# A change to a kernel

A Trainium2 kernel in raw Bass. Each change is traced through the code before it is run; then its result is given, and at the end why.

## The inputs

The reference program's inputs, by name, type and shape:

~~~text
L0_attn_x: float32 [8, 256, 128]
L0_attn_W_q: float32 [128, 128]
L0_attn_W_k: float32 [128, 128]
L0_attn_W_v: float32 [128, 128]
L0_attn_W_o: float32 [128, 128]
L0_ffn_gate_w: float32 [8, 128]
L0_ffn_shared_gate: float32 [256, 128]
L0_ffn_shared_up: float32 [256, 128]
L0_ffn_shared_down: float32 [128, 256]
L0_ffn_r_gate: float32 [8, 256, 128]
L0_ffn_r_up: float32 [8, 256, 128]
L0_ffn_r_down: float32 [8, 128, 256]
~~~

## The kernel

This version passes the check below. Parts that the changes do not touch are left out, as marked.

~~~python
from contextlib import ExitStack
import concourse.bass as bass
from concourse import mybir
from concourse.alu_op_type import AluOpType as ALU
import numpy as np
ACT = mybir.ActivationFunctionType
AX = mybir.AxisListType
F32 = mybir.dt.float32
BF16 = mybir.dt.bfloat16
I32 = mybir.dt.int32
U32 = mybir.dt.uint32
P = 128
D = 128
B, L = 8, 256
H, DH = 16, 8
F = 256
E = 8
N = B * L
TILES = N // P
CHUNK = 4
CHUNKS = TILES // CHUNK
SLOT_TILES = TILES + E - 1
FIRST = (4, 12)
# ... lines 24 to 29 stand in the diff
PIECES = [(0, 2), (2, 4), (4, 8), (8, 12), (12, 14), (14, TILES)]
LOAD_OF = [k for k, (j0, j1) in enumerate(LOADS) for j in range(j0, j1)]
ROW = D + 1
EPS = 1e-5
KROWS = 64
MCOL = 6 * DH
QUADS = H // 4
def build(nc, x_in, wqkv_in, wo_in, wgate_in, shgu_in, shdn_in, rgu_in, rdn_in, tab_in, tabb_in, out):
    ctx = ExitStack()
    with ctx:
        def sb(name, shape, dt):
            return ctx.enter_context(nc.sbuf_tensor(name, shape, dt))
        def sem(name):
            return ctx.enter_context(nc.semaphore(name))
        def sems(name, n):
            return [sem(f"{name}{i}") for i in range(n)]
        x = sb("x", [P, TILES, D], F32)
        wqkv = sb("wqkv", [D, 3 * D], F32)
        wo = sb("wo", [D, D], F32)
        wgate = sb("wgate", [D, E], F32)
        shgu = sb("shgu", [D, 2 * F], F32)
        shdn = sb("shdn", [P, 2, D], F32)
        rgu = sb("rgu", [D, E * 2 * F], F32)
# ... lines 53 to 65 left out
        tile_row = tab[:, o:o + SLOT_TILES]
        o += SLOT_TILES
# ... lines 68 to 97 left out
        ended = sb("ended", [1, SLOT_TILES, 3 * E], F32)
        expertf = sb("expertf", [1, SLOT_TILES], F32)
        expert = sb("expert", [1, SLOT_TILES], I32)
        xs = sb("xs", [P, TILES, ROW], F32)
        sgate = sb("sgate", [P, 2, 512], F32)
        sh = sb("sh", [P, 2, 2, 512], F32)
        xg = sb("xg", [P, SLOT_TILES, ROW], F32)
        spare = sb("spare", [P, SLOT_TILES], I32)
# ... lines 106 to 109 left out
        ys = sb("ys", [P, SLOT_TILES, D], F32)
        yg = xs[:, :, 0:D]
        xs_dram = nc.dram_tensor("xs_sorted", (SLOT_TILES * P, ROW), F32, kind="Internal").ap()
        xs_slots = xs_dram.rearrange("(j p) d -> p j d", p=P)
        y_dram = nc.dram_tensor("y_by_token", (N + SLOT_TILES * P, D), F32, kind="Internal").ap()
        stats2 = sb("stats2", [P, 2, 6], F32)
        meanvar2 = sb("meanvar2", [P, 2, 2, 2], F32)
        rstd2 = sb("rstd2", [P, 2, 2], F32)
        xn2 = sb("xn2", [P, 2, 2, D], F32)
        xnT2 = sb("xnT2", [D, 2, L], F32)
        rc = sb("rc", [P, 2, 2 * D], F32)
        rs = sb("rs", [P, 2, 2 * D], F32)
        rot = sb("rot", [P, 2, 2 * D], F32)
        rem = sb("rem", [P, 2, 2 * D], F32)
        parts = [sb(f"parts{u}", [P, 2, 2, H, KROWS], BF16) for u in range(2)]
        qT = [sb(f"qT{u}", [P, H // 2, L], BF16) for u in range(2)]
        kT = [sb(f"kT{u}", [P, H // 2, 2, L], BF16) for u in range(2)]
        vstage = sb("vstage", [P, 2, 2, D], F32)
        vx = [sb(f"vx{u}", [P, 2, H, 32], F32) for u in range(2)]
        negmax = sb("negmax", [P, 2, 2, H], F32)
        mrem = sb("mrem", [P, 2, H // 2], F32)
        probs = sb("probs", [P, 8, 2 * L], F32)
        pvs = sb("pvs", [P, 2, L], F32)
        rden = sb("rden", [P, 16, 2], F32)
        oatt = sb("oatt", [P, 2, D], F32)
# ... lines 135 to 141 stand in the diff
        def logits_of(n, b):
            s = STEP[n][b]
            return logits_bank[n][b][:, 0:(s.stop - s.start) * E]
        def turned_bank(n, c):
            return bank[2 * n + c % 2]
        x_loaded = sems("x_loaded", CHUNKS)
        gate_loaded = sem("gate_loaded")
        tab_loaded, shw_loaded, rw_loaded, aw_loaded = (sem(n) for n in ("tab_loaded", "shw_loaded", "rw_loaded", "aw_loaded"))
        consts_set, slots_set, slots_cleared = sem("consts_set"), sem("slots_set"), sem("slots_cleared")
        ln_stats, ln_rstd, xn_ready = sem("ln_stats"), sem("ln_rstd"), sem("xn_ready")
        xT_filled, xT_copied = sem("xT_filled"), sem("xT_copied")
        lg_filled = sem("lg_filled")
        top_ready, tanh_ready, score_ready, onehot_ready = (sem(n) for n in ("top_ready", "tanh_ready", "score_ready", "onehot_ready"))
        rank_filled, slot_ready = sem("rank_filled"), sem("slot_ready")
        xs_ready, scattered = sems("xs_ready", 2), sems("scattered", 2)
        expert_ready = sem("expert_ready")
        sg_filled, su_filled, ssilu, sh_ready, sy_filled, sy_added = (sem(n) for n in ("sg_filled", "su_filled", "ssilu", "sh_ready", "sy_filled", "sy_added"))
        xg_loaded = sems("xg_loaded", len(LOADS))
        gT_filled, gT_copied, gu_filled, rsilu, rh_ready = (sem(n) for n in ("gT_filled", "gT_copied", "gu_filled", "rsilu", "rh_ready"))
        hT_filled, hT_copied, ry_filled, ys_ready = (sem(n) for n in ("hT_filled", "hT_copied", "ry_filled", "ys_ready"))
        y_scattered, y_loaded = sems("y_scattered", 2), sems("y_loaded", len(PIECES))
        ffn_added, out_stored = sem("ffn_added"), sem("out_stored")
        dve_step, pool_step = sem("dve_step"), sem("pool_step")
        uses = ["qa", "ka", "qkv0", "qkv1", "back", "mb", "qb", "kb", "oT", "wo", "ma", "xT"]
        lag = dict(qa=1, ka=1, qkv0=2, qkv1=2, back=-1, mb=0, qb=1, kb=1, oT=-1, wo=-1, ma=1, xT=3)
        filled = {n: sem("filled_" + n) for n in uses}
        emptied = {n: sem("emptied_" + n) for n in uses}
        a_stats, a_rstd, a_xn = sem("a_stats"), sem("a_rstd"), sem("a_xn")
        roped, rotated, part1, rem_ready, part2, part3, vx_ready = (sem(n) for n in ("roped", "rotated", "part1", "rem_ready", "part2", "part3", "vx_ready"))
        s_filled, s_reduced, m_split = sem("s_filled"), sem("s_reduced"), sem("m_split")
# ... lines 172 to 178 stand in the diff
            def note(self, ins):
                ins.then_inc(self.s, 1)
                self.n += 1
            def link(self, ins):
                ins.then_inc(self.s, 1)
                self.n += 1
                self.eng.wait_ge(self.s, self.n)
        HH = H // 2
        AHEAD = 4
        class Turn:
            def __init__(self, i):
                self.i, self.u, self.v = i, i % 2, 1 - i % 2
                has = lambda k: 0 <= i + k < B
                self.e, self.m, self.pr, self.nx, self.nx2, self.f = (has(k) for k in (0, 1, 2, 3, 4, -1))
            def unit(self, n):
                k = n + H - HH + AHEAD
                b, half, k = (self.i + k // H, k % H // HH, k % HH)
                return (b, half, k) if 0 <= b < B else None
            def early(self, late):
                c = self.i - late - (B - CHUNKS)
                return c if 0 <= c < CHUNKS - 1 else None
        def st_bank(i, h):
            return (H * i + h) % 3
        def attention(turn, i0=-2):
            for i in range(i0, B + 1):
                turn(Turn(i))
        def routed(turn):
            for j in range(-1, SLOT_TILES + 1):
                turn(j, j % 2, lambda d, j=j: 0 <= j + d < SLOT_TILES)
        block = ctx.enter_context(nc.Block())
        @block.sync
        def _(sp):
            xv = x_in.rearrange("p (c i d) -> c p i d", i=CHUNK, d=D)
            sp.dma_start(x[:, 0:CHUNK, :], xv[0]).then_inc(x_loaded[0], 16)
            sp.dma_start(x[:, CHUNK:2 * CHUNK, :], xv[1]).then_inc(x_loaded[1], 16)
            sp.dma_start(tab[:], tab_in).then_inc(tab_loaded, 16)
            sp.dma_start(tabb[:], tabb_in).then_inc(tab_loaded, 16)
            sp.dma_start(wgate[:], wgate_in).then_inc(gate_loaded, 16)
            for c in range(2, CHUNKS):
                sp.dma_start(x[:, c * CHUNK:(c + 1) * CHUNK, :], xv[c]).then_inc(x_loaded[c], 16)
# ... lines 219 to 225 stand in the diff
            sp.dma_start(wo[:], wo_in).then_inc(aw_loaded, 16)
            for n in range(2):
                for k, (j0, j1) in enumerate(LOADS):
                    if k == 0:
                        sp.wait_ge(scattered[0], 16 * sum(FIRST[:n + 1]))
                    if j0 == (0, SURE)[n]:
                        sp.wait_ge(scattered[1], 16 * sum(TILES - f for f in FIRST[:n + 1]))
                    sp.dma_start(xg[:, j0:j1, :], xs_slots[:, j0:j1, :]).then_inc(xg_loaded[k], 16)
                if n == 0:
                    for k in range(len(LOADS)):
                        sp.wait_ge(xg_loaded[k], 16)
                    sp.dma_start(xs_slots[:, :, D:ROW].bitcast(I32), spare[:].unsqueeze(2), allow_slow_non_contiguous=True).then_inc(slots_cleared, 16)
                yv = y_dram[0:N, :].rearrange("(p i) d -> p i d", i=TILES)
                for k, (i0, i1) in enumerate(PIECES):
                    if i0 == 0:
                        sp.wait_ge(y_scattered[0], 16 * sum(HOME[:n + 1]))
                    if i0 == FIRST[n]:
                        sp.wait_ge(y_scattered[1], 16 * sum(SLOT_TILES - h for h in HOME[:n + 1]))
                    sp.dma_start(yg[:, i0:i1, :], yv[:, i0:i1, :]).then_inc(y_loaded[k], 16)
            ov = out.rearrange("p (i d) -> p i d", d=D)
            for i0, i1 in PIECES:
                sp.wait_ge(ffn_added, TILES + i1)
                sp.dma_start(ov[:, i0:i1, :], x[:, i0:i1, :]).then_inc(out_stored, 16)
            sp.wait_ge(out_stored, 16 * len(PIECES))
        @block.gpsimd
        def _(pool):
            g = nc.gpsimd
            st = Steps(pool, pool_step)
            g.memset(neghalf[:], -0.5).then_inc(consts_set, 1)
            pool.wait_ge(consts_set, 1)
            def ffn_rstd(n, c):
                pool.wait_ge(ln_stats, n * CHUNKS + c + 1)
                s = slice(c * CHUNK, (c + 1) * CHUNK)
                st.link(g.tensor_scalar_add(rstd[:, s], meanvar[:, s, 1], EPS))
                g.tensor_tensor(rstd[:, s], rstd[:, s], neghalf[:, s], ALU.pow).then_inc(ln_rstd, 1)
            def scatter(n, b, tiles):
                pool.wait_ge(slot_ready, 2 * n + b + 1)
                pool.wait_ge(slots_cleared, 16 * (n + 1))
                first = STEP[n][b].start
                done = sum(STEP[m][b].stop - STEP[m][b].start for m in range(n))
                for i in tiles:
                    pool.wait_ge(xs_ready[b], done + i - first + 1)
                    g.indirect_dma_start(
                        xs_dram, bass.IndirectOffsetOnAxis(ap=slot[:, i:i + 1], axis=0), xs[:, i, :], None,
                        bounds_check=SLOT_TILES * P - 1, oob_is_err=False).then_inc(scattered[b], 16)
            def scatter_results(n):
                for j in range(SLOT_TILES):
                    pool.wait_ge(xg_loaded[LOAD_OF[j]], 16 * (n + 1))
                    pool.wait_ge(ys_ready, n * SLOT_TILES + j + 1)
                    g.indirect_dma_start(
                        y_dram, bass.IndirectOffsetOnAxis(ap=xg[:, j, D:ROW].bitcast(U32), axis=0), ys[:, j, :], None,
                        bounds_check=N + SLOT_TILES * P - 1, oob_is_err=False).then_inc(y_scattered[int(j >= HOME[n])], 16)
# ... lines 278 to 284 stand in the diff
            scatter(0, 1, range(FIRST[0], TILES))
            pool.wait_ge(fills_set, 4)
            for u in range(2):
                v5 = vx[u][:].rearrange("p t (f s g) c -> p (t f) s g c", f=2, s=2)
                for s_ in range(2):
                    g.memset(v5[:, :, s_, :, 16 + s_:17 + s_], 1.0).then_inc(consts_set, 1)
                g.memset(parts[u][:, :, 1, :, MCOL:MCOL + 3], 1.0).then_inc(consts_set, 1)
            def turn(T, piece=None):
                i, u, v = T.i, T.u, T.v
                def split_max(b, half):
                    w, h0 = b % 2, half * HH
                    if b == 0:
                        pool.wait_ge(m_split, 1)
                    pool.wait_ge(s_reduced, H * b + HH * half + HH)
                    m = negmax[:, w, :, h0:h0 + HH]
                    mc = [parts[w][:, :, 0, h0:h0 + HH, MCOL + k] for k in range(3)]
                    st.link(g.tensor_copy(mc[0], m))
                    st.link(g.tensor_tensor(mrem[:], m, mc[0], ALU.subtract))
                    st.link(g.tensor_copy(mc[1], mrem[:]))
                    g.tensor_tensor(mc[2], mrem[:], mc[1], ALU.subtract).then_inc(m_split, 1)
                def clear_max_parts():
                    pool.wait_ge(filled["mb"], i + 1)
                    g.memset(parts[u][:, :, 0, :, MCOL:MCOL + 3], 0.0)
                def rotate(t):
                    pool.wait_ge(roped, 2 * (i + 2) + t + 1)
                    g.tensor_tensor(rot[:, t, :], rc[:, t, :], rs[:, t, :], ALU.add).then_inc(rotated, 1)
# ... lines 311 to 379 left out
            ffn_rstd(1, CHUNKS - 1)
# ... lines 381 to 384 left out
        def _(act):
            a = nc.scalar
            def copy_chunk(n, c):
                act.wait_ge(xT_filled, n * CHUNKS + c + 1)
# ... lines 389 to 392 left out
            def scale(n, b, tiles):
                act.wait_ge(score_ready, 2 * n + b + 1)
                for i in tiles:
                    a.activation(xs[:, i, 0:D], xn[:, i, :], ACT.Copy, scale=score[:, i:i + 1]).then_inc(xs_ready[b], 1)
            def ffn(n):
                def silu(c):
                    act.wait_ge(sg_filled, n * CHUNKS + c + 1)
                    if n * CHUNKS + c:
                        act.wait_ge(sh_ready, n * CHUNKS + c)
                    for k in range(2):
                        ins = a.activation(sgate[:, k, :], gate_bank[k][:], ACT.Silu)
# ... lines 404 to 417 left out
                else:
# ... lines 419 to 421 left out
                    copy_chunk(n, CHUNKS - 1)
# ... lines 423 to 426 left out
                r = n * SLOT_TILES
# ... lines 428 to 448 left out
            def attention_turn(T, piece=None):
# ... lines 450 to 455 left out
                def copy_keys(half, k):
# ... lines 457 to 459 left out
                    ins = a.copy(kT[v][64 * k:64 * k + 64, 4 * half:4 * half + 4, k, :], src[64 * k:64 * k + 64])
                    if k:
                        ins.then_inc(emptied[name], 1)
                    elif i == -1 and half == 0:
                        ins.then_inc(keys_half, 1)
# ... lines 465 to 520 left out
            act.wait_ge(consts_set, 1)
# ... lines 522 to 532 left out
        def _(dve):
            v_ = nc.vector
            st = Steps(dve, dve_step)
            def normalise(o_, x_, mv, r_):
                return v_.tensor_scalar(o_, x_, mv, r_, ALU.subtract, ALU.mult)
            def moments(n, c):
# ... lines 539 to 542 left out
                for i in range(c * CHUNK, (c + 1) * CHUNK):
                    ins = v_.bn_stats(stats[:, i, :], x[:, i, :])
                st.link(ins)
                for i in range(c * CHUNK, (c + 1) * CHUNK):
                    ins = v_.bn_aggr(meanvar[:, i, :], stats[:, i, :])
                ins.then_inc(ln_stats, 1)
            def normalise_chunk(n, c):
                dve.wait_ge(ln_rstd, n * CHUNKS + c + 1)
                for i in range(c * CHUNK, (c + 1) * CHUNK):
                    ins = normalise(xn[:, i, :], x[:, i, :], meanvar[:, i, 0:1], rstd[:, i:i + 1])
                    ins.then_inc(xn_ready, 1)
            def copy_chunk(n, c):
                dve.wait_ge(xT_filled, n * CHUNKS + c + 1)
                v_.tensor_copy(xnT[:, c * 512:(c + 1) * 512], turned_bank(n, c)[:]).then_inc(xT_copied, 1)
            def choose(n, b):
# ... lines 558 to 566 left out
                st.link(v_.tensor_tensor(is_top[:, s, :], is_top[:, s, :], em8, ALU.mult))
# ... lines 568 to 570 left out
            def weigh(n, b):
                s = STEP[n][b]
                dve.wait_ge(tanh_ready, 2 * n + b + 1)
                v_.tensor_scalar(score[:, s], tanh_half[:, s], 0.5, 0.5, ALU.mult, ALU.add).then_inc(score_ready, 1)
            def place_pages(n, b):
# ... lines 576 to 579 left out
                if b == 0:
                    count = ranks[:, FIRST[n], :].unsqueeze(1).unsqueeze(3).to_broadcast([P, 2, E, 16])
                    st.link(v_.tensor_tensor(over[:], count, limits.unsqueeze(2).to_broadcast([P, 2, E, 16]), ALU.is_ge))
                    st.link(v_.tensor_reduce(pages[:, 1:3, :], over[:], AX.X, ALU.add))
                    st.note(v_.tensor_tensor(moved[:, 0, :, E:2 * E], pages_to_start[:, :, E:2 * E], by_e(pages[:, 1, :], E), ALU.mult))
                    st.link(v_.tensor_tensor(moved[:, 1], pages_to_start, by_e(flat(pages[:, 1:3, :]), 2 * E), ALU.mult))
                    st.link(v_.tensor_reduce(starts[:, 1:3, :], moved[:], AX.X, ALU.add))
                    st.note(v_.scalar_tensor_tensor(out=limit[:, 1:3, :], in0=pages[:, 1:3, :], scalar=float(P), in1=starts[:, 1:3, :], op0=ALU.mult, op1=ALU.add))
                else:
                    count = ranks[:, TILES, :].unsqueeze(2).to_broadcast([P, E, 16])
                    st.link(v_.tensor_tensor(over[:, 0], count, limits[:, 1, :].unsqueeze(1).to_broadcast([P, E, 16]), ALU.is_ge))
                    st.link(v_.tensor_reduce(pages[:, 3, :], over[:, 0], AX.X, ALU.add))
                    st.link(v_.tensor_tensor(moved[:, 1], pages_to_start, by_e(flat(pages[:, 2:4, :]), 2 * E), ALU.mult))
                    st.link(v_.tensor_reduce(starts[:, 3, :], moved[:, 1], AX.X, ALU.add))
                    st.note(v_.scalar_tensor_tensor(out=limit[:, 3, :], in0=pages[:, 3, :], scalar=float(P), in1=starts[:, 3, :], op0=ALU.mult, op1=ALU.add))
                lo = 1 + b
                st.link(v_.tensor_tensor(further[:], starts[:, lo + 1, :], starts[:, lo, :], ALU.subtract))
            def place_rows(n, b):
# ... lines 598 to 602 left out
                st.link(v_.tensor_tensor(slot8[:, s, :], ranks[:, s, :], by_tile(starts[:, lo, :]), ALU.add))
                st.link(v_.tensor_tensor(past[:, s, :], slot8[:, s, :], by_tile(limit[:, lo, :]), ALU.is_ge))
                st.link(v_.tensor_tensor(past[:, s, :], past[:, s, :], by_tile(further[:]), ALU.mult))
                st.link(v_.tensor_tensor(slot8[:, s, :], slot8[:, s, :], past[:, s, :], ALU.add))
                st.link(v_.tensor_tensor(slot8[:, s, :], slot8[:, s, :], onehot[:, s, :], ALU.mult))
                st.link(v_.tensor_reduce(slotf[:, s], slot8[:, s, :], AX.X, ALU.add))
# ... lines 609 to 612 left out
            def find_experts(n):
                st.link(v_.tensor_tensor(ended[:], flat_limit.unsqueeze(1).to_broadcast([1, SLOT_TILES, 3 * E]),
                                         tile_row[0:1, :].unsqueeze(2).to_broadcast([1, SLOT_TILES, 3 * E]), ALU.is_le))
                st.link(v_.tensor_reduce(expertf[:], ended[:], AX.X, ALU.add))
                st.link(v_.tensor_copy(expert[:], expertf[:]))
                v_.tensor_scalar(expert[:], expert[:], E - 1, None, ALU.bitwise_and).then_inc(expert_ready, 1)
            def make_slots():
                dve.wait_ge(tab_loaded, 32)
                v_.tensor_copy(xg[:, :, D].bitcast(I32), spare_no).then_inc(slots_set, 1)
                v_.tensor_copy(spare[:], spare_no)
                v_.tensor_copy(xs[:, :, D].bitcast(I32), token_no)
            flat_limit = limit[0:1, 1:4, :].rearrange("p s e -> p (s e)")
            def ffn(n):
                def shared_hidden(c):
                    k0 = n * CHUNKS + c
                    dve.wait_ge(ssilu, 2 * k0 + 2)
                    if k0 >= 2:
                        dve.wait_ge(sy_filled, k0 - 1)
                    for k in range(2):
                        dve.wait_ge(su_filled, 2 * k0 + k + 1)
                        ins = v_.tensor_tensor(sh[:, c % 2, k, :], sgate[:, k, :], up_bank[k][:], ALU.mult)
                    ins.then_inc(sh_ready, 1)
                def shared_add(c):
# ... lines 636 to 642 stand in the diff
                    make_slots()
                    moments(n, 2)
                    normalise_chunk(n, 1)
                    moments(n, 3)
                    choose(n, 0)
                    normalise_chunk(n, 2)
                    weigh(n, 0)
                    normalise_chunk(n, 3)
                    place(n, 0)
                    choose(n, 1)
                    weigh(n, 1)
                    place(n, 1)
                    shared_hidden(0)
                    shared_hidden(1)
                    shared_add(0)
                else:
                    moments(n, CHUNKS - 1)
                    shared_hidden(0)
                    normalise_chunk(n, CHUNKS - 1)
                    shared_hidden(1)
                    shared_add(0)
                    choose(n, 1)
# ... lines 665 to 677 stand in the diff
                        dve.wait_ge(rsilu, r + j + 2)
                        if r + j >= 1:
                            dve.wait_ge(hT_filled, r + j)
                        v_.tensor_tensor(rh[:, 1 - u, :], rsg[:, 1 - u, :], gu_bank[1 - u][:, F:2 * F], ALU.mult).then_inc(rh_ready, 1)
                    if has(-1):
                        dve.wait_ge(ry_filled, r + j)
                        v_.tensor_copy(ys[:, j - 1, :], ry_bank[:, 0:D]).then_inc(ys_ready, 1)
                    if n == 0:
                        beside_routed(j)
# ... lines 687 to 697 stand in the diff
            def turn(T, piece=None):
                i, u, v = T.i, T.u, T.v
                def copy_queries(name):
                    w, seq = (u, i) if name == "mb" else (v, i + 1)
                    h0 = 0 if name[1] == "a" else 4
                    dve.wait_ge(filled[name], seq + 1)
                    bk = stbank[2] if (i, name) == (-1, "ma") else work[uses.index(name) % 2]
                    v_.tensor_copy(qT[w][:, h0:h0 + 4, :].rearrange("p r s -> p (r s)"), bk[:].bitcast(BF16)).then_inc(emptied[name], 1)
                def maxima(b, half, k):
                    w, h0 = b % 2, half * HH
                    dve.wait_ge(s_filled, H * b + HH * half + k + 1)
                    pair, t = k // 2, k % 2
                    v_.tensor_reduce(negmax[:, w, t, h0 + 2 * pair:h0 + 2 * pair + 2], sbank[k % 2][:].rearrange("p (a s) -> p a s", a=2),
                                     AX.X, ALU.max, negate=True).then_inc(s_reduced, 1)
                def rope(t):
                    name = f"qkv{t}"
                    dve.wait_ge(filled[name], i + 3)
                    if i >= -1:
                        dve.wait_ge(rotated, 2 * (i + 1) + t + 1)
                    bk = stbank[t] if i == -1 else work[uses.index(name) % 2]
                    qk = bk[:, 0:2 * D]
                    heads = lambda a_: a_.rearrange("p (h d) -> p h d", d=DH)
                    pairs = lambda a_: a_.rearrange("p (h r two) -> p h r two", r=DH // 2, two=2)
                    sn = sin[:, t, :].rearrange("p (r two) -> p r two", two=2)
                    v_.tensor_tensor(heads(rc[:, t, :]), heads(qk), cos[:, t, :].unsqueeze(1).to_broadcast([P, 2 * H, DH]), ALU.mult)
                    for odd in range(2):
                        ins = v_.tensor_tensor(pairs(rs[:, t, :])[:, :, :, odd], pairs(qk)[:, :, :, 1 - odd],
                                               sn[:, :, odd].unsqueeze(1).to_broadcast([P, 2 * H, DH // 2]), ALU.mult)
# ... lines 726 to 739 left out
                def divide():
# ... lines 741 to 746 left out
                    for k in range(2):
                        ins = v_.tensor_tensor(ov[:, :, k], bk[:, :, :, k * DH:(k + 1) * DH],
                                               rv[:, :, :, k].unsqueeze(3).to_broadcast([P, 4, 4, DH]), ALU.mult)
# ... lines 750 to 755 left out
                def add_attention():
                    dve.wait_ge(filled["wo"], i)
                    v_.tensor_tensor(tile(2 * (i - 1), 2), work[uses.index("wo") % 2][:, 0:L], tile(2 * (i - 1), 2), ALU.add).then_inc(emptied["wo"], 1)
# ... lines 759 to 772 left out
                def rotate(t):
                    dve.wait_ge(roped, t + 1)
                    v_.tensor_tensor(rot[:, t, :], rc[:, t, :], rs[:, t, :], ALU.add).then_inc(rotated, 1)
# ... lines 776 to 810 left out
                def copy_keys():
                    dve.wait_ge(filled["ka"], 1)
                    src = work[uses.index("ka") % 2][:].bitcast(BF16).rearrange("p (r s) -> p r s", r=4)
                    v_.tensor_copy(kT[0][64:128, 0:4, 1, :], src[64:128]).then_inc(emptied["ka"], 1)
# ... lines 815 to 874 left out
                if j == 15:
                    turn(Turn(-3), "rows")
                if j == 16:
                    turn(Turn(-2), "rows")
                if j == 17:
                    turn(Turn(-3), "normalise")
                if j == 18:
                    turn(Turn(-3), "turned")
                    turn(Turn(-2), "normalise")
                if j == 20:
                    turn(Turn(-2), "rotate 0")
                if j == 21:
                    turn(Turn(-2), "rotate 1")
            v_.memset(zero[:], 0.0).then_inc(zero_set, 1)
            st.note(v_.memset(moved[:, 0, :, 0:E], 0.0))
            st.link(v_.memset(xg[:], 0.0))
            moments(0, 0)
            ffn(0)
            attention(turn)
            ffn(1)
        @block.tensor
        def _(pe):
# ... lines 897 to 902 stand in the diff
                    pe.wait_ge(xT_copied, n * CHUNKS + c - 1)
                for i in range(CHUNK):
                    ins = t_.transpose(turned_bank(n, c)[:, i * P:(i + 1) * P], xn[:, c * CHUNK + i, :], ident)
                ins.then_inc(xT_filled, 1)
            def logits(n, c):
                if n == 0 and c == 0:
                    pe.wait_ge(gate_loaded, 16)
                pe.wait_ge(xT_copied, n * CHUNKS + c + 1)
                b = int(c * CHUNK >= FIRST[n])
                for i in range(c * CHUNK, (c + 1) * CHUNK):
                    at = (i - STEP[n][b].start) * E
                    ins = mm(logits_of(n, b)[:, at:at + E], xnT[:, i * P:(i + 1) * P], wgate[:])
                if (c + 1) * CHUNK == STEP[n][b].stop:
                    ins.then_inc(lg_filled, 1)
            def count(n, b):
                pe.wait_ge(onehot_ready, 2 * n + b + 1)
                if b:
                    pe.wait_ge(slot_ready, 2 * n + 1)
                oh = onehotb[:]
                s = STEP[n][b]
                mm(rank[:, s.start * E:s.stop * E], upper, oh[:, s, :].rearrange("p i e -> p (i e)"), start=(b == 0), stop=False, skip_group_check=True)
                for i in range(s.start, s.stop):
                    w = TILES - i
                    ins = mm(rank[:, (i + 1) * E:].rearrange("p (i e) -> p i e", e=E), onesb,
                             oh[:, i:i + 1, :].to_broadcast([P, w, E]), start=False, stop=(i == s.stop - 1), skip_group_check=True)
                ins.then_inc(rank_filled, 1)
            def shared_gate(n, c, halves=range(2)):
                k0 = n * CHUNKS + c
                if k0:
                    pe.wait_ge(ssilu, 2 * k0)
                for k in halves:
                    ins = mm(gate_bank[k][:], shgu[:, k * P:(k + 1) * P], xnT[:, c * 512:(c + 1) * 512])
                if k:
                    ins.then_inc(sg_filled, 1)
            def shared_up(n, c):
                k0 = n * CHUNKS + c
                if k0:
# ... lines 940 to 955 stand in the diff
                    if j < 2 or LOAD_OF[j] != LOAD_OF[j - 1]:
                        pe.wait_ge(xg_loaded[LOAD_OF[j]], 16 * (n + 1))
                    if r + j >= 2:
                        pe.wait_ge(gT_copied, r + j - 1)
                    t_.transpose(gT_bank[j % 2][:, 0:P], xg[:, j, 0:D], ident).then_inc(gT_filled, 1)
# ... lines 961 to 971 stand in the diff
                    pe.wait_ge(shw_loaded, 32)
                    shared_gate(n, 0, [0])
                    count(n, 1)
                    shared_gate(n, 0, [1])
                    shared_up(n, 0)
                    shared_gate(n, 1)
                    shared_up(n, 1)
                    shared_down(n, 0)
                    shared_gate(n, 2)
                else:
                    pe.wait_ge(emptied["wo"], B)
                    shared_gate(n, 1)
                    shared_up(n, 1)
                    turn_chunk(n, CHUNKS - 1)
                    shared_down(n, 0)
                    logits(n, CHUNKS - 1)
                    shared_gate(n, 2)
                    count(n, 1)
                shared_up(n, 2)
# ... lines 991 to 1005 stand in the diff
                    if has(1):
# ... lines 1007 to 1022 stand in the diff
                        if r + j >= 2:
                            pe.wait_ge(ys_ready, r + j - 1)
                        for k in range(2):
                            ins = mm(ry_bank[:, 0:D], rhT[:, v, k, :], rdn[:, bass.ds(experts[j - 1] * (2 * D) + k * D, D)], start=(k == 0), stop=(k == 1))
                        ins.then_inc(ry_filled, 1)
                    if n == 0 and j == 18:
                        pe.wait_ge(sy_added, CHUNKS)
                        attention_turn(Turn(-3), "rows")
                    if n == 0 and j == 19:
                        pe.wait_ge(aw_loaded, 32)
                        attention_turn(Turn(-2), "project")
                    if n == 0 and j == 22:
                        attention_turn(Turn(-2), "rows")
                if n == 0:
                    turn_g(0)
                    turn_g(1)
                routed(turn)
            def attention_turn(T, piece=None):
                i, u, v = T.i, T.u, T.v
                def work_bank(name):
                    if (i, name) == (-1, "ma"):
                        return stbank[2]
# ... lines 1045 to 1049 left out
                    if i == -1:
                        before_, seq = {"qa": ("qkv0", 0), "ka": ("xT", 1), "qb": ("qa", 0), "kb": ("ka", 0)}[name]
                        pe.wait_ge(emptied[before_], seq + 1)
                        if before_ == "ka":
                            pe.wait_ge(keys_half, 1)
# ... lines 1055 to 1063 left out
                def turn_parts(name):
# ... lines 1065 to 1067 left out
                    for pair in range(4):
                        for t in range(2):
                            h = h0 + 2 * pair
                            at = (2 * pair + t) * P
                            ins = t_.transpose(to[:, at:at + P], parts[w][:, t, q, h:h + 2, :].rearrange("p a c -> p (a c)"), identb)
                    ins.then_inc(filled[name], 1)
                def scores(b, half, k):
                    w, h0, at = b % 2, half * HH // 2, H * b + HH * half + k
                    if k == 0:
                        for name in (("qa", "ka"), ("qb", "kb"))[half]:
                            pe.wait_ge(emptied[name], b + 1)
                        if b == 0 and half == 0:
                            pe.wait_ge(keys_half, 1)
# ... lines 1081 to 1083 left out
                    mm(sbank[k % 2][:], qT[w][:, h0 + pair, t * P:(t + 1) * P],
                       kT[w][:, h0 + pair, :, :].rearrange("p a s -> p (a s)")).then_inc(s_filled, 1)
                def scores_t(h):
# ... lines 1087 to 1092 left out
                    for k in range(2):
                        ins = mm(stbank[st_bank(i, h)][:, k * L:(k + 1) * L], kT[u][:, h // 2, h % 2, k * P:(k + 1) * P], qT[u][:, h // 2, :])
                    ins.then_inc(st_filled, 1)
                def values(b, k):
# ... lines 1097 to 1102 left out
                    for c in range(2):
                        for g in range(4):
                            h = 4 * k + g
                            ins = mm(pvbank[32 * g:32 * g + 32, f_ * L:(f_ + 1) * L], vx[b % 2][:, c, h, :],
                                     probs[:, h % 8, c * L:(c + 1) * L], start=(s2 == 0 and c == 0), stop=(s2 == 1 and c == 1))
                    ins.then_inc(pv_done, 1)
                def project(t):
# ... lines 1110 to 1112 left out
                    mm(w[:, 0:3 * D], xnT2[:, u, t * P:(t + 1) * P], wqkv[:]).then_inc(filled[f"qkv{t}"], 1)
                def turn_back():
                    w = work_bank("back")
                    pe.wait_ge(pv_copied, i)
                    for c in range(4):
                        ins = t_.transpose(w[:, c * P:(c + 1) * P], pvs[:, c % 2, (c // 2) * P:(c // 2 + 1) * P], ident)
                    ins.then_inc(filled["back"], 1)
                def turn_out():
                    w = work_bank("oT")
                    pe.wait_ge(emptied["back"], i)
                    for t in range(2):
                        ins = t_.transpose(w[:, t * P:(t + 1) * P], oatt[:, t, :], ident)
                    ins.then_inc(filled["oT"], 1)
                def project_out():
                    w = work_bank("wo")
                    pe.wait_ge(emptied["oT"], i)
                    for t in range(2):
                        ins = mm(w[:, t * P:(t + 1) * P], oT[:, t * P:(t + 1) * P], wo[:])
                    ins.then_inc(filled["wo"], 1)
                def turn_normalised():
                    w = work_bank("xT")
                    pe.wait_ge(a_xn, 2 * (i + 3) + 2)
                    for t in range(2):
                        ins = t_.transpose(w[:, t * P:(t + 1) * P], xn2[:, v, t, :], ident)
# ... lines 1137 to 1149 left out
                for n in range(H):
# ... lines 1151 to 1162 left out
                    if i == B - 1 and n == 14:
                        count(1, 0)
# ... lines 1165 to 1183 left out
                        project(1)
                    if n == 5 and T.f:
                        turn_back()
                    if n == 5 and T.e:
                        pe.wait_ge(m_split, 2 * i + 2)
                        turn_parts("mb")
                    if n == 6 and T.e:
                        values(i, 0)
                    if n == (5 if i == -1 else 7) and T.m:
                        turn_parts("qb")
                    if n == (5 if i == -1 else 8) and T.m:
                        turn_parts("kb")
                    if n == 9 and T.f:
                        turn_out()
                    if n == 10 and T.e:
                        values(i, 1)
                    if n == 12 and T.f:
                        project_out()
                    if n == (11 if i == -1 else 14) and T.m:
                        pe.wait_ge(m_split, 2 * (i + 1) + 1)
                        turn_parts("ma")
                    if n == 14 and T.nx and i >= 0:
                        turn_normalised()
# ... lines 1207 to 1217 stand in the diff
    f = np.float32
    freqs = np.exp((-np.log(10000.0)).astype(f) * np.arange(0, DH, 2, dtype=f) / f(DH)).astype(f)
    angle = (np.arange(L, dtype=f)[:, None] * freqs).astype(f)
    by_tile = lambda a: a.reshape(2, P, DH).transpose(1, 0, 2).reshape(P, 2 * DH)
    cos = by_tile(np.repeat(np.cos(angle), 2, axis=1))
    sin = by_tile(np.stack([-np.sin(angle), np.sin(angle)], axis=-1))
    row = lambda a: np.tile(np.asarray(a, f).reshape(1, -1), (P, 1))
    ones = np.ones((E, E))
    tab = np.concatenate([np.eye(P, dtype=f), cos, sin, row([np.arange(1, 17) * P, np.arange(16) * P + 1]),
                          row(P * np.concatenate([np.triu(ones, 1), np.tril(ones, -1)], axis=1)), row(np.arange(E) - E),
                          row(np.arange(SLOT_TILES) * P), np.arange(N, dtype=f).reshape(P, TILES), N + np.arange(SLOT_TILES * P, dtype=f).reshape(-1, P).T], axis=1)
    tabb = np.concatenate([np.eye(P), np.triu(np.ones((P, P)), 1), np.ones((P, P))], axis=1)
    return np.ascontiguousarray(tab, f), tabb
def kernel(L0_attn_x, L0_attn_W_q, L0_attn_W_k, L0_attn_W_v, L0_attn_W_o, L0_ffn_gate_w, L0_ffn_shared_gate,
           L0_ffn_shared_up, L0_ffn_shared_down, L0_ffn_r_gate, L0_ffn_r_up, L0_ffn_r_down):
    import ml_dtypes
    import concourse.bacc as bacc
    from concourse.bass_utils import run_bass_kernel_spmd as run
    tab, tabb = tables()
    cols = lambda *a: np.concatenate([np.transpose(w) for w in a], axis=1)
    two = np.concatenate([np.transpose(L0_ffn_r_gate, (2, 0, 1)), np.transpose(L0_ffn_r_up, (2, 0, 1))], axis=2)
    arrays = {
        "x": np.reshape(np.transpose(np.reshape(L0_attn_x, (TILES, P, D)), (1, 0, 2)), (P, TILES * D)),
# ... lines 1241 to 1244 left out
        "shdn": np.transpose(np.reshape(np.transpose(L0_ffn_shared_down), (2, P, D)), (1, 0, 2)),
# ... lines 1246 to 1257 left out
~~~

## The check

Each version is built for the chip and then run in the instruction-level simulator with its race detector on. The run must end, and the outputs must be finite and agree with the reference within bounds. A version can fail by a data race, a semaphore race, a deadlock, NaN or inf, wrong values, a read of memory that it has not written, or a refusal by the build. The simulator fills memory that was never written with NaN and refuses most reads of bytes that still belong to an earlier tile. The race detector takes semaphore waits and drains, with what follows from them, as order. Queue order serves between TensorE's matmuls and transposes, except in the row-tile case below; on another engine it does not order a compute instruction's write after an earlier compute instruction's read, whatever the distance. It also counts as data races, when nothing orders them, two engines on one PSUM bank and 32-partition quadrant, reads included; two matmuls from different row tiles of one tiling mode into one bank and quadrant; and two Pool instructions in which different Q7 cores both read or both write the same 16 partitions, the cores being counted from each operand's start partition. A wait on an engine's compute instruction covers its earlier compute instructions. Most reads of SBUF or PSUM bytes last written under another tensor's name are refused, padding included.

## Change 1, to the kernel above

~~~diff
--- before.py
+++ after.py
@@ -24,6 +24,7 @@
 STEP = [(slice(0, f), slice(f, TILES)) for f in FIRST]
 BEFORE_RSTD = 3
 HELD = 4
+IDLE_PRODUCTS = 16
 SURE = FIRST[1] - (E - 1)
 LOADS = [(0, 2), (2, SURE), (SURE, 8), (8, 12), (12, 16), (16, 20), (20, SLOT_TILES)]
 HOME = [f + E - 1 for f in FIRST]
@@ -135,7 +136,7 @@
         oT = sb("oT", [D, L], F32)
         bank = [ctx.enter_context(nc.psum_tensor(f"bank{i}", [P, 512], F32)) for i in range(8)]
         work, sbank, stbank, pvbank = bank[0:2], bank[2:4], bank[4:7], bank[7]
-        gate_bank, up_bank, down_bank, rank_bank = bank[4:6], bank[6:8], bank[1], bank[2]
+        gate_bank, up_bank, down_bank, rank_bank = bank[4:6], bank[6:8], (bank[1], bank[0]), bank[2]
         gT_bank, gu_bank, hT_bank, ry_bank = bank[4:6], bank[6:8], bank[3], bank[2]
         logits_bank = ((bank[3], bank[7]), (bank[3], bank[0]))
         rank = rank_bank[:, 0:(TILES + 1) * E]
@@ -172,7 +173,7 @@
         st_filled, exp_done, pv_done, pv_copied = sem("st_filled"), sem("exp_done"), sem("pv_done"), sem("pv_copied")
         o_ready = sem("o_ready")
         zero_set, fills_set = sem("zero_set"), sem("fills_set")
-        keys_half = sem("keys_half")
+        keys_half, keys_cleared = sem("keys_half"), sem("keys_cleared")
         class Steps:
             def __init__(self, eng, s):
                 self.eng, self.s, self.n = eng, s, 0
@@ -219,7 +220,7 @@
             sp.dma_start(shgu[:], shgu_in).then_inc(shw_loaded, 16)
             sp.dma_start(shdn[:], shdn_in).then_inc(shw_loaded, 16)
             sp.wait_ge(slots_set, 1)
-            sp.dma_start(xs_slots, xg[:]).then_inc(slots_cleared, 16)
+            sp.dma_start(xs_dram.rearrange("(p j) d -> p j d", j=SLOT_TILES), xg[:]).then_inc(slots_cleared, 16)
             sp.dma_start(rgu[:], rgu_in).then_inc(rw_loaded, 16)
             sp.dma_start(rdn[:], rdn_in).then_inc(rw_loaded, 16)
             sp.dma_start(wqkv[:], wqkv_in).then_inc(aw_loaded, 16)
@@ -278,7 +279,7 @@
                     if n == 0:
                         beside_routed(j)
             for u in range(2):
-                g.memset(kT[u][:].bitcast(F32), 0.0).then_inc(consts_set, 1)
+                g.memset(kT[u][:].bitcast(F32), 0.0).then_inc(keys_cleared, 1)
             for c in range(CHUNKS):
                 ffn_rstd(0, c)
             scatter(0, 0, range(FIRST[0]))
@@ -636,7 +637,7 @@
                     dve.wait_ge(sy_filled, n * CHUNKS + c + 1)
                     s = slice(c * CHUNK, (c + 1) * CHUNK)
                     xc = x[:, s, :].rearrange("p i d -> p (i d)")
-                    v_.scalar_tensor_tensor(out=xc, in0=down_bank[:], scalar=0.5, in1=xc, op0=ALU.mult, op1=ALU.add).then_inc(sy_added, 1)
+                    v_.scalar_tensor_tensor(out=xc, in0=down_bank[c % 2][:], scalar=0.5, in1=xc, op0=ALU.mult, op1=ALU.add).then_inc(sy_added, 1)
                 if n == 0:
                     moments(n, 1)
                     normalise_chunk(n, 0)
@@ -665,13 +666,14 @@
                     weigh(n, 1)
                     place_pages(n, 1)
                 shared_hidden(2)
+                find_experts(n)
                 if n:
                     place_rows(n, 1)
                 shared_add(1)
-                find_experts(n)
                 shared_hidden(3)
-                shared_add(2)
-                shared_add(3)
+                if n == 0:
+                    shared_add(2)
+                    shared_add(3)
                 r = n * SLOT_TILES
                 def turn(j, u, has):
                     if has(1):
@@ -687,11 +689,15 @@
                 routed(turn)
                 if n:
                     for k in range(len(PIECES)):
+                        if PIECES[k][0] in (8, 12):
+                            shared_add(PIECES[k][0] // CHUNK)
                         add_experts(n, k)
             def add_experts(n, k):
                 i0, i1 = PIECES[k]
                 if i0 == 0:
-                    dve.wait_ge(sy_added, CHUNKS * (n + 1))
+                    dve.wait_ge(sy_added, CHUNKS * n + (CHUNKS, 2)[n])
+                if n and i0 in (8, 12):
+                    dve.wait_ge(sy_added, CHUNKS * n + i0 // CHUNK + 1)
                 dve.wait_ge(y_loaded[k], 16 * (n + 1))
                 v_.scalar_tensor_tensor(out=x[:, i0:i1, :], in0=yg[:, i0:i1, :], scalar=0.5, in1=x[:, i0:i1, :],
                                         op0=ALU.mult, op1=ALU.add).then_inc(ffn_added, i1 - i0)
@@ -897,6 +903,10 @@
             t_ = nc.tensor
             def mm(o_, l, r, start=True, stop=True, **k):
                 return t_.matmul(o_, l, r, start=start, stop=stop, **k)
+            def idle_products(count):
+                zeros = kT[0][:, 0, :, :].rearrange("p a s -> p (a s)")
+                for k in range(count):
+                    mm(bank[6][:], zeros[:, 0:P], zeros)
             def turn_chunk(n, c):
                 pe.wait_ge(xn_ready, (n * CHUNKS + c + 1) * CHUNK)
                 if c >= 2:
@@ -940,16 +950,18 @@
                     pe.wait_ge(sh_ready, k0)
                 for k in range(2):
                     mm(up_bank[k][:], shgu[:, F + k * P:F + (k + 1) * P], xnT[:, c * 512:(c + 1) * 512]).then_inc(su_filled, 1)
-            def shared_down(n, c):
+            def shared_down(n, c, tiles=range(CHUNK)):
                 k0 = n * CHUNKS + c
-                pe.wait_ge(sh_ready, k0 + 1)
-                if k0:
-                    pe.wait_ge(sy_added, k0)
-                for i in range(CHUNK):
+                if tiles[0] == 0:
+                    pe.wait_ge(sh_ready, k0 + 1)
+                    if c >= 2:
+                        pe.wait_ge(sy_added, k0 - 1)
+                for i in tiles:
                     for k in range(2):
-                        ins = mm(down_bank[:, i * P:(i + 1) * P], sh[:, c % 2, k, i * P:(i + 1) * P], shdn[:, k, :],
+                        ins = mm(down_bank[c % 2][:, i * P:(i + 1) * P], sh[:, c % 2, k, i * P:(i + 1) * P], shdn[:, k, :],
                                  start=(k == 0), stop=(k == 1))
-                ins.then_inc(sy_filled, 1)
+                if tiles[-1] == CHUNK - 1:
+                    ins.then_inc(sy_filled, 1)
             def ffn(n):
                 r = n * SLOT_TILES
                 def turn_g(j):
@@ -961,11 +973,15 @@
                 if n == 0:
                     pe.wait_ge(tab_loaded, 32)
                     turn_chunk(n, 0)
+                    idle_products(3)
                     logits(n, 0)
                     turn_chunk(n, 1)
+                    idle_products(3)
                     logits(n, 1)
                     count(n, 0)
+                    idle_products(1)
                     turn_chunk(n, 2)
+                    idle_products(2)
                     turn_chunk(n, 3)
                     logits(n, 2)
                     logits(n, 3)
@@ -991,15 +1007,16 @@
                 shared_down(n, 1)
                 shared_gate(n, 3)
                 shared_up(n, 3)
-                shared_down(n, 2)
+                pe.wait_ge(expert_ready, n + 1)
+                pe.load(expert_regs, expert[0:1, :])
+                experts = [t_.snap(r_, min_val=0, max_val=E - 1) for r_ in expert_regs]
                 if n:
                     pe.wait_ge(ssilu, 2 * CHUNKS * (n + 1))
                     turn_g(0)
                     turn_g(1)
-                pe.wait_ge(expert_ready, n + 1)
-                pe.load(expert_regs, expert[0:1, :])
-                experts = [t_.snap(r_, min_val=0, max_val=E - 1) for r_ in expert_regs]
-                shared_down(n, 3)
+                else:
+                    shared_down(n, 2)
+                    shared_down(n, 3)
                 if n == 0:
                     pe.wait_ge(rw_loaded, 32)
                 def turn(j, u, has):
@@ -1007,16 +1024,22 @@
                         pe.wait_ge(gT_copied, r + j + 2)
                         if r + j >= 1:
                             pe.wait_ge(rh_ready, r + j)
+                        if n and j == -1:
+                            pe.wait_ge(sh_ready, CHUNKS * (n + 1))
                         mm(gu_bank[1 - u][:], xgT[:, 1 - u, :], rgu[:, bass.ds(experts[j + 1] * (2 * F), 2 * F)]).then_inc(gu_filled, 1)
                     if has(3):
                         turn_g(j + 3)
                     if has(0):
+                        if n and j == SLOT_TILES - 1:
+                            shared_down(n, 2, range(0, 2))
                         pe.wait_ge(rh_ready, r + j + 1)
                         if r + j >= 1:
                             pe.wait_ge(hT_copied, r + j)
                         for k in range(2):
                             ins = t_.transpose(hT_bank[:, k * P:(k + 1) * P], rh[:, u, k * P:(k + 1) * P], ident)
                         ins.then_inc(hT_filled, 1)
+                    if n and j == SLOT_TILES:
+                        shared_down(n, 2, range(2, 3))
                     if has(-1):
                         v = 1 - u
                         pe.wait_ge(hT_copied, r + j)
@@ -1207,11 +1230,15 @@
                     if n == 15 and T.e:
                         values(i, 2)
             expert_regs = [pe.alloc_register(f"expert{k}") for k in range(SLOT_TILES)]
+            pe.wait_ge(keys_cleared, 1)
+            idle_products(IDLE_PRODUCTS)
             ffn(0)
             for s_ in (gT_copied, rh_ready, hT_copied, ys_ready):
                 pe.wait_ge(s_, SLOT_TILES)
             attention(attention_turn)
             ffn(1)
+            shared_down(1, 2, range(3, CHUNK))
+            shared_down(1, 3)
 TAB_COLS = P + 4 * DH + 4 * E + 2 * E * E + E + SLOT_TILES + TILES + SLOT_TILES
 TABB_COLS = 3 * P
 def tables():
~~~

### Trace

1. Hunks in order.
- `IDLE_PRODUCTS = 16` is added.
- `down_bank` becomes the pair (bank1, bank0).
- `keys_cleared` is new.
- The clearing DMA of `xs_dram` uses rows `(p j)`.
- The `kT` memsets increment `keys_cleared` instead of `consts_set`.
- `shared_add` reads `down_bank[c % 2]`.
- DVE `find_experts` moves up, and for n=1 adds 2 and 3 move behind the routed turns.
- `add_experts` gets new `sy_added` counts.
- PE gains `idle_products` (bank6, `kT[0]`).
- `shared_down` takes a tile range and waits one add less for chunks 2 and 3, and on no add for chunks 0 and 1.
- The expert registers load earlier. For n=1 the downs 2 and 3 move to the end, and a `sh_ready` wait is added at j=-1.

2. `consts_set` formerly received 1 + 2 + 6 = 9 increments and now receives 7. The printed waits are `pool.wait_ge(consts_set, 1)` and `act.wait_ge(consts_set, 1)`. Both are met by the `neghalf` memset, which comes first on Pool in either version. Any further wait in left-out lines cannot be judged.

3. Idle operands: `kT[0][:, 0, :, :]` is [128, 2, 256] BF16, flattened to 512 columns. The stationary operand is 128x128 and the output is 512 fp32, which is exactly one 2 KiB bank. Are the bytes written? `pe.wait_ge(keys_cleared, 1)` is met by the u=0 memset, Pool's first `kT` write, under the same tensor name. Later writers of `kT[0]` (ACT, and DVE's `copy_keys` after `filled["ka"]`) follow later PE instructions, so those waits cover the idle reads.

4. Is the memset of `kT[1]` still ordered before the key copies? Pool runs it before `ffn_rstd(0, 0)`, whose `ln_rstd` DVE waits for. DVE's `xn_ready` reaches PE, and PE's later fills reach ACT. The chain covers it.

5. Bank6 in ffn(0) before `shared_up(0, 0)`: the turned banks are 0 and 1, logits are in 3 and 7, rank is in 2, gate is in 4 and 5. No other engine touches bank6 until `su_filled`. PE writes come in issue order, and `start=True` makes the real product overwrite the zeros. The idle products are harmless there.

6. Clearing DMA: both sides are [128, 23, 129], and 128*23 rows cover all of `xs_dram`. Row p*23+j now carries `spare_no[p, j]` = N + 128j + p. Do spare numbers still differ? This is only a permutation of 2944 distinct values with maximum N+2943, inside `bounds_check`. Scatters of one round therefore never meet in `y_dram`. Across rounds, round 1's `xg_loaded` waits follow SP's waits for all 23 round-0 scatters (`y_scattered[0]` and `[1]` before the y loads). Scatters into `xs_dram` still wait for `slots_cleared`. Values stay right, since spare rows are never read as tokens.

7. Down banks, n=0. down(0) writes bank1 and down(1) writes bank0. The turned chunks there were copied out before `logits(0, 3)`, which waits `xT_copied` 4. down(2) waits `sy_added` 1, so add(0) has freed bank1. down(3) waits 2, so add(1) has freed bank0. Attention pieces on banks 0 and 1 begin at j=18 after `pe.wait_ge(sy_added, CHUNKS)`.

8. Down banks, n=1. `pe.wait_ge(emptied["wo"], B)` covers bank1, and the oT wait before `project_out` covers bank0. The new risk: `logits_bank[1][1]` is bank0, written by `logits(1, 3)` and read by `choose(1, 1)`, and down(1, 1) now overwrites it. Before that down stands `count(1, 1)`, which waits `onehot_ready` 4. The body of `choose` is partly left out. The printed `logits(0, ...)` case has the same shape: b=1 sits in bank7, and `shared_up(0, 0)` overwrites bank7 with only the waits of `count(0, 1)` on DVE between them. The one-hot must be derived from the logits, so the wait closes this as far as the printed lines tell.

9. n=1, down(2): k0=6, waits `sh_ready` 7 and `sy_added` 5 (round 1's add(0)), writes bank1. down(3): k0=7, waits 8 and 6, writes bank0. Its `sh` halves 0 and 1 hold chunks 2 and 3, and no later `shared_hidden` overwrites them. The tile ranges are 0-1 at j=22, 2 at j=23, then 3 after ffn(1), so `sy_filled` rises once, to 7, and down(3) brings 8. Each column group opens and closes its k pair contiguously, so a bank-wide clearing of the bits loses no partial sum.

10. DVE order, n=0: hidden(2), experts, add(1), hidden(3), add(2), add(3). PE order: down(1), gate(3), up(3), expert wait, down(2), down(3). hidden(2) needs `sy_filled` 1. up(3) needs `sh_ready` 3 from hidden(2). `find_experts` follows without any PE dependency. add(1) needs down(1), already issued. hidden(3) needs `sy_filled` 2. There is no cycle.

11. n=1: hidden(3) waits `sy_filled` 6, given by down(1, 1), ahead of the expert wait on PE. PE's `ssilu` 16 needs silu(3), whose `sh_ready` 7 comes from hidden(2). The old down(3) also guarded banks 6 and 7 against DVE's reading of the up products. The replacement `pe.wait_ge(sh_ready, 8)` stands before the j=-1 product into `gu_bank[0]`, and the j=0 product into bank7 comes later. That guard survives, and hidden(3) needs nothing from the routed turns.

12. `find_experts` reads `limit[0:1, 1:4]`. `place_pages(n, 1)` notes that write and then links `further`, so the wait covers it. `place_rows` does not need `expert`. The old `expert` contents were loaded by PE in round 0, long before. The register reload lies after all round-0 uses in PE program order.

13. Tail adds: `CHUNKS * n + (CHUNKS, 2)[n]` is 6 for n=1, met by adds 0 and 1. At piece (8, 12), `shared_add(2)` waits `sy_filled` 7, then the wait is `sy_added` 7. At (12, 14), 8 and 8. Piece (14, 16) follows add(3). DVE's routed turns end before these, and PE's last downs need only adds 0 and 1, so neither side blocks. Output DMAs read a piece after `ffn_added` 16+i1, and the later adds touch other columns of `x`. During add(2) DVE reads bank1 while PE writes bank0, with no shared bank.

14. No fault was found. The riskiest new access is down(1, 1) over the logits in bank0, closed by `pe.wait_ge(onehot_ready, 2 * n + b + 1)`. The remaining doubt is an unseen `consts_set` count. The version is expected to pass.

Verdict before the run: it passes the check (chance of passing: 86 in 100).

### Result

The version passed the check.

## Why change 1 passed

A near version failed with a data race:

~~~text
RaceCondition: Single-core race (core 0)
READ(x) without proper synchronization with prior op WRITE(x) which is DVE instruction #640, but this READ is only synchronized with DVE instructions through #635.
Prior Instruction I-3093 : DVE TensorScalarPtr wait:S[sy_filled]>=7 out=[dt.float32@x_set+1024:[[2048, 128], [1, 512]]] in=[dt.float32@bank1_set:[[512, 128], [1, 512]], 0.5, dt.float32@x_set+1024:[[2048, 128], [1, 512]]] op0=AluOpType.mult reverse0=False op1=AluOpType.add reverse1=False apply_transpose=False is_tensor_scalar_addr=False is_scalar_tensor_tensor=True is_tensor_tensor_scan=False negate_second_output=False  update:S[sy_added]++1
[cut]
~~~

From that version to this one:

~~~diff
--- before.py
+++ after.py
@@ -697,4 +697,6 @@
                 if i0 == 0:
                     dve.wait_ge(sy_added, CHUNKS * n + (CHUNKS, 2)[n])
+                if n and i0 in (8, 12):
+                    dve.wait_ge(sy_added, CHUNKS * n + i0 // CHUNK + 1)
                 dve.wait_ge(y_loaded[k], 16 * (n + 1))
                 v_.scalar_tensor_tensor(out=x[:, i0:i1, :], in0=yg[:, i0:i1, :], scalar=0.5, in1=x[:, i0:i1, :],
~~~

The easiest place to break is the round-1 tail on DVE. `shared_add(2)` and `shared_add(3)` now run between the `add_experts` pieces, each just ahead of a piece that rereads the same `x` tiles. For n=1, `i0 == 0` now waits only for `sy_added` 4 + 2 = 6, which covers adds 0 and 1.

The added `dve.wait_ge(sy_added, CHUNKS * n + i0 // CHUNK + 1)` gives 7 at piece (8, 12) and 8 at (12, 14). Piece (14, 16) comes after the wait for 8.

The near version lacks exactly this wait. Its message names the write as I-3093, a DVE instruction on `x_set+1024` (8 tiles of 128) that waits `sy_filled` 7 and increments `sy_added`. That is `shared_add(2)`, DVE #640, while the read was synchronized only through #635. The cut message does not name the reader; likely it is `add_experts(1, 3)`.

The kernel before the change finished all four adds of the round earlier and waited for `CHUNKS * (n + 1)` = 8 before piece 0.

The message reports the missing order, and the rule behind it is in the Trainium skill's VectorE page: on that engine the automatic DRAIN after every op does not make a same-engine read after write safe, while a semaphore does. The near version on a chip: not run.

The trace in hindsight. The forecast was right. Step 13 decided it: it counted 6, then 7 at (8, 12) and 8 at (12, 14), which recount correctly. It listed the waits without saying that the last two are needed against a DVE read of a DVE write, and step 14 ranked the logits overwrite as riskier.

Step 2 left `consts_set` waits in unprinted lines open, and step 8 inferred from unprinted lines of `choose` that the one-hot follows the logits reads. The pass settles both doubts for the simulator.

To carry over. When an add is moved to just before another VectorE instruction that rereads its output, recount the semaphore wait between the two for every piece, since queue order there does not make a read after write safe.
